# A change to a kernel

A Trainium2 kernel in raw Bass for eight cores. Each change is traced through the code before it is run; then its result is given, and at the end why.

## The inputs

From the reference program:

~~~python
kernel_name = 'mk_recurrent_d1_jaxref_2048_3e6a37'
~~~

The reference program's inputs, by name, type and shape, before any split over the cores:

~~~text
L0_attn_x: float32 [8, 2048, 2048]
L0_attn_Wq: float32 [2048, 4096]
L0_attn_Wk: float32 [2048, 1024]
L0_attn_Wv: float32 [2048, 512]
L0_attn_Wo: float32 [2048, 2048]
L0_attn_lq1: float32 [16, 128]
L0_attn_lq2: float32 [16, 128]
L0_attn_lk1: float32 [16, 128]
L0_attn_lk2: float32 [16, 128]
L0_attn_rms_w: float32 [128]
L0_ffn_w_up: float32 [4096, 2048]
L0_ffn_w_down: float32 [2048, 4096]
~~~

## The kernel

This version passes the check below. Parts that the changes do not touch are left out, as marked.

~~~python
import numpy as np
import ml_dtypes
import concourse.bass as bass
import concourse.mybir as mybir
from concourse.bass_utils import run_bass_kernel_spmd
from concourse.alu_op_type import AluOpType as AO
from contextlib import ExitStack
F32 = mybir.dt.float32
BF16 = mybir.dt.bfloat16
I8 = mybir.dt.int8
AF = mybir.ActivationFunctionType
AX = mybir.AxisListType.X
T = 2048
# ... lines 14 to 20 stand in the diff
NE = E // 128
NF2 = IFF // 128
NW_ELEM = float(E * IFF)
C0 = 1.0 / (127.0 ** 3 * 2048.0 * 64.0)
ISQ = float(1.0 / np.sqrt(128.0))
def _host_consts():
    th = 10000.0 ** (-np.arange(128, dtype=np.float64) / 128.0)
    ang = th[:, None] * np.arange(T, dtype=np.float64)[None, :]
    cos, sin = np.cos(ang), np.sin(ang)
    c_lo = np.concatenate([cos[0:64], cos[0:64]], 0).astype(np.float32)
    s_lo = np.concatenate([-sin[0:64], sin[0:64]], 0).astype(np.float32)
# ... lines 32 to 38 stand in the diff
    while v.max() > 0:
        par ^= (v & 1)
        v >>= 1
    h128 = np.where(par == 0, 1.0, -1.0)
    return {"c_lo": c_lo, "s_lo": s_lo, "c_hi": c_hi, "s_hi": s_hi, "tri": tri,
            "h128b": h128.astype(ml_dtypes.bfloat16),
# ... lines 45 to 51 stand in the diff
        b = h * 256
        cols += [b + 2 * j for j in range(64)] + [b + 2 * j + 1 for j in range(64)]
        cols += [b + 2 * j for j in range(64, 128)] + [b + 2 * j + 1 for j in range(64, 128)]
    return np.array(cols)
class Chain:
    def __init__(self, sem):
        self.sem, self.n = sem, 0
# ... lines 59 to 62 left out
def build_program():
# ... lines 64 to 69 left out
    wo = dt("wo", [E, E], F32, "ExternalInput")
    wupT = dt("wupT", [E, IFF], F32, "ExternalInput")
    wdnT = dt("wdnT", [IFF, E], F32, "ExternalInput")
    lqk = [dt(n, [128, 16], F32, "ExternalInput") for n in ("lq1", "lq2", "lk1", "lk2")]
# ... lines 74 to 87 stand in the diff
    qT_h = dt("qT_h", [128, H * 2 * T], BF16, "Internal")
    kT_h = dt("kT_h", [128, KVH * 2 * T], BF16, "Internal")
    v_h = dt("v_h", [128, KVH * T], BF16, "Internal")
    s_hbm = dt("s_hbm", [128, NE * T], BF16, "Internal")
    h2_h = dt("h2_h", [128, NF2 * T], F32, "Internal")
# ... lines 93 to 99 stand in the diff
        wsu_s = sbuf("wsu_s", [1, 1], F32)
        wsd_s = sbuf("wsd_s", [1, 1], F32)
# ... lines 102 to 115 stand in the diff
        _layernorm(nc, sem, dve, locals())
        _hadamard1(nc, sem, dve, locals())
        _project(nc, sem, dve, locals())
        with ExitStack() as pa:
            attT = pa.enter_context(nc.sbuf_tensor("attT", [128, H * T], BF16))
            _attention(nc, sem, dve, attT, locals())
            _wo(nc, sem, attT, locals())
# ... lines 123 to 128 left out
def _lambda(nc, sem, dve, g):
    loaded, mul, mm, ex, sub, rep = (sem("l_" + n) for n in
                                     ("ld", "mul", "mm", "ex", "sub", "rep"))
    with ExitStack() as ph:
        sb = lambda n, sh: ph.enter_context(nc.sbuf_tensor(n, sh, F32))
        pt = lambda n: ph.enter_context(nc.psum_tensor(n, [128, 512], F32))
        l = [sb(f"lam_l{i}", [128, 16]) for i in range(4)]
        row1, row2, lamrow = sb("row1", [1, 16]), sb("row2", [1, 16]), sb("lamrow", [1, 16])
        p0, p1, p2 = pt("p0"), pt("p1"), pt("p2")
        loads = [(g["tri_s"], g["trid"]), (g["h128b_s"], g["h128bd"]),
# ... lines 139 to 145 stand in the diff
                for d, s in loads:
                    e.dma_start(out=d[:, :], in_=s[:, :]).then_inc(loaded, 16)
            @blk.vector
            def _(e):
                e.wait_ge(loaded, 16 * len(loads))
                e.tensor_mul(l[0][:, :], l[0][:, :], l[2][:, :])
# ... lines 152 to 158 stand in the diff
                e.wait_ge(mul, 1)
                e.matmul(p0[0:1, 0:16], g["onc"][:, :], l[0][:, :], start=True, stop=True)
                e.matmul(p1[0:1, 0:16], g["onc"][:, :], l[1][:, :],
                         start=True, stop=True).then_inc(mm, 1)
                e.wait_ge(sub, 1)
                e.matmul(p2[:, 0:16], g["onr"][:, :], lamrow[:, :],
                         start=True, stop=True).then_inc(mm, 1)
            @blk.scalar
            def _(e):
                e.wait_ge(mm, 1)
# ... lines 169 to 175 stand in the diff
    wupT, wdnT = g["wupT"], g["wdnT"]
    tiles = [(wupT, r, c) for r in range(16) for c in range(2)] + \
            [(wdnT, r, 0) for r in range(32)]
    with ExitStack() as ph:
        sb = lambda n, sh: ph.enter_context(nc.sbuf_tensor(n, sh, F32))
        pt = lambda n: ph.enter_context(nc.psum_tensor(n, [128, 512], F32))
# ... lines 182 to 188 left out
        def load(e, par):
            for i in range(par, 64, 2):
# ... lines 191 to 193 left out
                e.dma_start(out=wst[par][:, :],
                            in_=w[r * 128:(r + 1) * 128,
                                  c * 2048:(c + 1) * 2048]).then_inc(ld[par], 16)
        with nc.Block() as blk:
            @blk.sync
            def _(e):
                load(e, 0)
            @blk.gpsimd
            def _(e):
                load(e, 1)
            @blk.vector
            def _(e):
# ... lines 206 to 210 left out
                for k in range(2):
                    e.reduce_sum(cols[k][:, :], acc[:, 32 * k:32 * k + 32],
                                 axis=AX).then_inc(col, 1)
                for k in range(2):
# ... lines 215 to 217 left out
                    e.reciprocal(rtmp[k][:, :], ws[k][:, :]).then_inc(rt, 1)
# ... lines 219 to 223 left out
            def _(e):
                for k in range(2):
                    e.wait_ge(col, k + 1)
                    e.matmul(pA[k][0:1, 0:1], g["onc"][:, :], cols[k][:, :],
                             start=True, stop=True).then_inc(mm, 1)
                for k in range(2):
                    e.wait_ge(rt, k + 1)
                    e.matmul(pC[k][:, 0:1], g["onr"][:, :], rtmp[k][:, :],
                             start=True, stop=True).then_inc(mm, 1)
            @blk.scalar
            def _(e):
                for k in range(2):
                    e.wait_ge(mm, 3 + k)
                    e.copy(out=rws[k][:, :], in_=pC[k][:, 0:1]).then_inc(rep, 1)
def _layernorm(nc, sem, dve, g):
    sq, vst, sr, xn, tp, cp = (sem("n_" + n) for n in ("sq", "var", "sd", "xn", "tp", "cp"))
    ld, sto = ([sem(f"n_{n}{i}") for i in range(2)] for n in ("ld", "st"))
    x, xnT_h = g["x"], g["xnT_h"]
    with ExitStack() as ph:
        sb = lambda n, sh, ty=F32: ph.enter_context(nc.sbuf_tensor(n, sh, ty))
        two = lambda n, sh, ty=F32: [sb(f"{n}{i}", sh, ty) for i in range(2)]
# ... lines 245 to 248 left out
        psT = [ph.enter_context(nc.psum_tensor(f"psT{i}", [128, 1024], BF16)) for i in range(4)]
        with nc.Block() as blk:
            @blk.sync
            def _(e):
                for t in range(16):
                    if t >= 2:
                        e.wait_ge(xn, t - 1)
                    e.dma_start(out=xt[t % 2][:, :],
                                in_=x[t * 128:(t + 1) * 128, :]).then_inc(ld[t % 2], 16)
            @blk.scalar
            def _(e):
                def copies(t):
# ... lines 261 to 263 left out
                    for f in range(16):
                        e.wait_ge(tp, 16 * t + f + 1)
                        e.copy(out=xstg[p][:, f * 128:(f + 1) * 128],
                               in_=psT[f % 4][:, 0:128]).then_inc(cp, 1)
# ... lines 268 to 299 left out
            def _(e):
                for t in range(16):
                    e.wait_ge(xn, t + 1)
                    for f in range(16):
                        n = 16 * t + f
                        if n >= 4:
                            e.wait_ge(cp, n - 3)
                        e.transpose(psT[f % 4][:, 0:128], xnbf[t % 2][:, f * 128:(f + 1) * 128],
                                    g["idn_s"][:, :]).then_inc(tp, 1)
            @blk.gpsimd
            def _(e):
                for t in range(16):
                    e.wait_ge(cp, 16 * (t + 1))
                    e.dma_start(out=xnT_h.rearrange("p (f t) -> p f t", f=16)[
                                    :, :, t * 128:(t + 1) * 128],
                                in_=xstg[t % 2][:, :].rearrange("p (f c) -> p f c", f=16)
                                ).then_inc(sto[t % 2], 16)
                for p in range(2):
                    e.wait_ge(sto[p], 16 * 8)
# ... lines 319 to 322 left out
        pairs = [(i, i | b) for i in range(nt) if not (i & b)]
# ... lines 324 to 348 left out
    mm, ev, bf, fold, tree, rep, qd = (
        sem("h_" + n) for n in ("mm", "ev", "bf", "fold", "tree", "rep", "q"))
# ... lines 351 to 354 left out
        sb = lambda n, sh, ty=F32: ph.enter_context(nc.sbuf_tensor(n, sh, ty))
# ... lines 356 to 412 left out
            def _(e):
                for tc in range(4):
                    if tc >= 2:
                        e.wait_ge(qd, tc - 1)
                    for f in range(16):
                        e.wait_ge(mm, 16 * tc + f + 1)
                        e.copy(out=W[(tc % 2) * 24 + f][:, :], in_=psH[f % 4][:, :]).then_inc(ev, 1)
# ... lines 420 to 453 left out
            def _(e):
                for tc in range(4):
                    e.wait_ge(qd, tc + 1)
                    for f in range(16):
                        e.dma_start(out=xq_h[:, f * T + tc * 512:f * T + (tc + 1) * 512],
                                    in_=qbf[tc % 2][:, f * 512:(f + 1) * 512]).then_inc(sto[tc % 2], 16)
                for b in range(2):
                    e.wait_ge(sto[b], 16 * 32)
def _project(nc, sem, dve, g):
# ... lines 463 to 468 left out
    qT_h, kT_h, v_h = g["qT_h"], g["kT_h"], g["v_h"]
    OTS = [("k", 0, 0), ("k", 0, 1), ("v", 0, 0)] + [("q", h, c) for h in range(4) for c in range(2)]
    with ExitStack() as ph:
        sb = lambda n, sh, ty=F32: ph.enter_context(nc.sbuf_tensor(n, sh, ty))
# ... lines 473 to 496 left out
        with nc.Block() as blk:
# ... lines 498 to 511 left out
            def _(e):
                def weights(gr):
# ... lines 514 to 526 left out
                    for o in range(8):
                        for ec in range(16):
                            col = gr * 1024 + o * 128
# ... lines 530 to 534 left out
                for gr, tc, kind, h, c, n, r in order():
# ... lines 536 to 544 left out
                    else:
                        e.wait_ge(rope, r + 1)
                        to, col = (kT_h, gr * 2 + c) if kind == "k" else (qT_h, (4 * gr + h) * 2 + c)
# ... lines 548 to 554 left out
            def _(e):
                nv = 0
                for gr, tc, kind, h, c, n, r in order():
                    p, xp = gr % 2, (gr * 4 + tc) % 2
                    if n % 44 == 0:
                        e.wait_ge(wl[p], 16 * 176 * (gr // 2 + 1))
                    if n % 11 == 0:
                        e.wait_ge(xl[xp], 16 * 16 * ((gr * 4 + tc) // 2 + 1))
                    if n >= 4:
                        e.wait_ge(ev, ev_total(n - 3))
                    w, col = {"k": (wkst[p], c * 2048), "v": (wvst[p], 0),
# ... lines 566 to 571 left out
                    if kind == "v":
                        e.wait_ge(ev, n + 1)
                        for i in range(4):
                            if nv >= 4:
                                e.wait_ge(vcp, nv - 3)
                            e.transpose(psV[i][:, 0:128], vbfb[:, i * 128:(i + 1) * 128],
                                        g["idn_s"][:, :]).then_inc(vtp, 1)
                            nv += 1
            @blk.scalar
            def _(e):
                nv = 0
                for gr, tc, kind, h, c, n, r in order():
                    e.wait_ge(mm, n + 1)
                    if kind == "v":
                        if nv:
                            e.wait_ge(vtp, nv)
                        e.copy(out=vbfb[:, :], in_=psP[n % 4][:, :]).then_inc(ev, 1)
                        for i in range(4):
# ... lines 590 to 592 left out
                            e.copy(out=vstg[i][:, :], in_=psV[i][:, 0:128]).then_inc(vcp, 1)
                            nv += 1
                    else:
# ... lines 596 to 600 left out
                        e.copy(out=Xs[b][64:128, :], in_=psP[n % 4][0:64, :]).then_inc(ev, 1)
            @blk.vector
            def _(e):
                e.wait_ge(tab, 16 * 4)
                for gr, tc, kind, h, c, n, r in order():
# ... lines 606 to 608 left out
                    sl = slice(tc * 512, (tc + 1) * 512)
                    e.wait_ge(ev, n + 1)
                    if r >= 3:
                        e.wait_ge(qst[b], 16 * (r // 3))
                    e.tensor_mul(m1b[b][:, :], Xc[b][:, :], ctab[c][:, sl])
# ... lines 614 to 869 stand in the diff
    sto = [sem(f"o_st{i}") for i in range(4)]
    wo, s_hbm = g["wo"], g["s_hbm"]
    with ExitStack() as ph:
        wost = [ph.enter_context(nc.sbuf_tensor(f"wost{i}", [128, 2048], BF16)) for i in range(3)]
        sstg = [ph.enter_context(nc.sbuf_tensor(f"sstg{i}", [128, 512], BF16)) for i in range(4)]
        psS = [ph.enter_context(nc.psum_tensor(f"psS{i}", [128, 512], F32)) for i in range(4)]
        with nc.Block() as blk:
# ... lines 877 to 911 left out
            def _(e):
                for n in range(64):
                    e.wait_ge(mm, n + 1)
                    if n >= 4:
                        e.wait_ge(sto[n % 4], 16 * (n // 4))
                    e.copy(out=sstg[n % 4][:, :], in_=psS[n % 4][:, :]).then_inc(ev, 1)
def _up(nc, sem, g):
# ... lines 919 to 922 left out
    with ExitStack() as ph:
        sb = lambda n, sh, ty=F32: ph.enter_context(nc.sbuf_tensor(n, sh, ty))
# ... lines 925 to 931 left out
        with nc.Block() as blk:
            @blk.sync
            def _(e):
                for f in range(16):
                    e.dma_start(out=xqs[:, f * T:(f + 1) * T],
                                in_=xq_h[:, f * T:(f + 1) * T]).then_inc(xl, 16)
                for o in range(NF2):
                    if o >= 3:
                        e.wait_ge(i8d, o - 2)
                    for ec in range(16):
                        e.dma_start(out=wstg[o % 3][:, ec * 128:(ec + 1) * 128],
                                    in_=wupT[ec * 128:(ec + 1) * 128, o * 128:(o + 1) * 128]
                                    ).then_inc(wl[o % 3], 16)
            @blk.scalar
            def _(e):
                def ternary(o):
# ... lines 948 to 950 left out
                    e.activation(i8sl[o % 3][:, :], wstg[o % 3][:, :], AF.Copy,
                                 scale=g["rwsu"][:, :]).then_inc(i8d, 1)
# ... lines 953 to 995 left out
            def _(e):
                for o in range(NF2):
                    for tc in range(4):
                        e.wait_ge(tt, 4 * o + tc + 1)
                        e.dma_start(out=h2_h[:, o * T + tc * 512:o * T + (tc + 1) * 512],
                                    in_=h2b[tc][:, :]).then_inc(sto[tc], 16)
                for tc in range(4):
                    e.wait_ge(sto[tc], 16 * 32)
def _hadamard2(nc, sem, dve, K2, g):
    ld, mm, ev, bf, fold, tree, rep, qd = (sem("g_" + n) for n in
                                           ("ld", "mm", "ev", "bf", "fold", "tree", "rep", "q"))
    h2_h, mrow1, betar, combo = g["h2_h"], g["mrow1"], g["betar"], g["combo"]
    with ExitStack() as ph:
        sb = lambda n, sh, ty=F32: ph.enter_context(nc.sbuf_tensor(n, sh, ty))
# ... lines 1010 to 1048 left out
            def _(e):
                for n in range(8 * NF2):
                    e.wait_ge(mm, n + 1)
                    e.copy(out=W[n % NF2][:, :], in_=psH[n % 4][:, 0:256]).then_inc(ev, 1)
# ... lines 1053 to 1088 left out
def _down(nc, sem, K2, g):
    brm, brc, wl, i8d, cl, mm, us, gs, sgd, tp, xa = (
        sem("d_" + n) for n in ("brm", "brc", "wl", "i8", "cl", "mm", "us", "gs", "sg", "tp",
                                "xa"))
    sl_, xl, sto = ([sem(f"d_{n}{i}") for i in range(2)] for n in ("sl", "xl", "st"))
    wdnT, s_hbm, x, out, betar = g["wdnT"], g["s_hbm"], g["x"], g["out"], g["betar"]
    with ExitStack() as ph:
        sb = lambda n, sh, ty=F32: ph.enter_context(nc.sbuf_tensor(n, sh, ty))
# ... lines 1097 to 1107 left out
        with nc.Block() as blk:
            @blk.sync
            def _(e):
                for o in range(16):
                    if o:
                        e.wait_ge(i8d, o)
                    for ec in range(32):
                        e.dma_start(out=wst2[:, ec * 128:(ec + 1) * 128],
                                    in_=wdnT[ec * 128:(ec + 1) * 128, o * 128:(o + 1) * 128]
                                    ).then_inc(wl, 16)
# ... lines 1118 to 1124 left out
                def turn(n):
                    b = n % 2
                    e.wait_ge(sgd, n + 1)
                    for i in range(4):
                        k = 4 * n + i
                        if k >= 3:
                            e.wait_ge(xa, k - 2)
                        e.transpose(psX[k % 3][:, 0:128], sgb[b][:, i * 128:(i + 1) * 128],
                                    g["idn_s"][:, :]).then_inc(tp, 1)
# ... lines 1134 to 1148 left out
            def _(e):
                def ternary(o):
# ... lines 1151 to 1153 left out
                    e.activation(i8s2[:, :], wst2[:, :], AF.Copy,
                                 scale=g["rwsd"][:, :]).then_inc(i8d, 1)
                for tc in range(4):
                    e.wait_ge(brm, tc + 1)
                    e.copy(out=brep[:, tc * 512:(tc + 1) * 512], in_=psB[:, :]).then_inc(brc, 1)
# ... lines 1159 to 1167 left out
            def _(e):
                def clip(o):
# ... lines 1170 to 1172 left out
                    e.tensor_scalar(tsl2[o % 2][:, :], i8s2[:, :], 1.0, -1.0,
                                    AO.min, AO.max).then_inc(cl, 1)
                def add_x(n):
# ... lines 1176 to 1179 left out
                    for i in range(4):
                        k = 4 * n + i
                        e.wait_ge(tp, k + 1)
# ... lines 1183 to 1186 left out
                for o in range(16):
                    if o + 1 < 16:
                        clip(o + 1)
                    for tc in range(4):
# ... lines 1191 to 1201 left out
                        if n >= 2:
                            e.wait_ge(tp, 4 * (n - 1))
# ... lines 1204 to 1231 left out
def _prep_inputs(L0_attn_x, L0_attn_Wq, L0_attn_Wk, L0_attn_Wv, L0_attn_Wo,
                 L0_attn_lq1, L0_attn_lq2, L0_attn_lk1, L0_attn_lk2,
                 L0_attn_rms_w, L0_ffn_w_up, L0_ffn_w_down):
    cons = _host_consts()
# ... lines 1236 to 1242 left out
    base = {
# ... lines 1244 to 1247 left out
        "lk2": np.ascontiguousarray(np.asarray(L0_attn_lk2, dtype=f32).T),
        "rmsw": np.ascontiguousarray(np.asarray(L0_attn_rms_w, dtype=f32).reshape(128, 1)),
        "c_lo": cons["c_lo"], "s_lo": cons["s_lo"],
        "c_hi": cons["c_hi"], "s_hi": cons["s_hi"],
# ... lines 1252 to 1258 stand in the diff
    for b in range(8):
        m = dict(base)
        m["x"] = np.ascontiguousarray(xs[b])
        in_maps.append(m)
# ... lines 1263 to 1272 left out
~~~

## The check

Each version is built for the chip and then run in the instruction-level simulator with its race detector on. The run must end, and the outputs must be finite and agree with the reference within bounds. A version can fail by a data race, a semaphore race, a deadlock, NaN or inf, wrong values, a read of memory that it has not written, or a refusal by the build. The simulator fills memory that was never written with NaN and refuses most reads of bytes that still belong to an earlier tile.

## Change 1, to the kernel above

~~~diff
--- before.py
+++ after.py
@@ -14,7 +14,7 @@
 E = 2048
 H = 16
 KVH = 4
-NEG = -1e30
+NEG = -1e34
 LAM = 0.8 - 0.6 * float(np.exp(-0.3 * 0))
 CR = 1.0 - LAM
 IFF = 4096
@@ -32,7 +32,7 @@
     c_hi = np.concatenate([cos[64:128], cos[64:128]], 0).astype(np.float32)
     s_hi = np.concatenate([-sin[64:128], sin[64:128]], 0).astype(np.float32)
     tri = np.where(np.arange(128)[None, :] > np.arange(128)[:, None],
-                   np.float32(NEG), np.float32(0.0)).astype(np.float32)
+                   NEG, 0.0).astype(ml_dtypes.bfloat16)
     ii, jj = np.meshgrid(np.arange(128), np.arange(128), indexing="ij")
     v = (ii & jj).astype(np.int64)
     par = np.zeros((128, 128), dtype=np.int64)
@@ -45,7 +45,9 @@
             "h128f": h128.astype(np.float32),
             "idn": np.eye(128).astype(ml_dtypes.bfloat16),
             "ones_r": np.ones((1, 128), dtype=np.float32),
-            "ones_c": np.ones((128, 1), dtype=np.float32)}
+            "ones_c": np.ones((128, 1), dtype=np.float32),
+            "ones": np.ones((128, 128), dtype=np.float32),
+            "epsidn": (128.0 * 1e-8 * np.eye(128)).astype(np.float32)}
 def _perm_cols(nheads):
     cols = []
     for h in range(nheads):
@@ -74,14 +76,15 @@
     rmswd = dt("rmsw", [128, 1], F32, "ExternalInput")
     cd = [dt("c_lo", [128, T], F32, "ExternalInput"), dt("c_hi", [128, T], F32, "ExternalInput")]
     sd = [dt("s_lo", [128, T], F32, "ExternalInput"), dt("s_hi", [128, T], F32, "ExternalInput")]
-    trid = dt("trid", [128, 128], F32, "ExternalInput")
+    trid = dt("trid", [128, 128], BF16, "ExternalInput")
     h128bd = dt("h128bd", [128, 128], BF16, "ExternalInput")
     h128fd = dt("h128fd", [128, 128], F32, "ExternalInput")
     idnd = dt("idnd", [128, 128], BF16, "ExternalInput")
     ones_rd = dt("ones_rd", [1, 128], F32, "ExternalInput")
     ones_cd = dt("ones_cd", [128, 1], F32, "ExternalInput")
     eps1d = dt("eps1d", [128, 1], F32, "ExternalInput")
-    eps2d = dt("eps2d", [128, 1], F32, "ExternalInput")
+    onesd = dt("onesd", [128, 128], F32, "ExternalInput")
+    epsidnd = dt("epsidnd", [128, 128], F32, "ExternalInput")
     out = dt("out", [T, E], F32, "ExternalOutput")
     xnT_h = dt("xnT_h", [128, NE * T], BF16, "Internal")
     xq_h = dt("xq_h", [128, NE * T], BF16, "Internal")
@@ -93,7 +96,7 @@
     with ExitStack() as st:
         sbuf = lambda n, sh, ty: st.enter_context(nc.sbuf_tensor(n, sh, ty))
         sem = lambda n: st.enter_context(nc.semaphore(n))
-        lamrep = sbuf("lamrep", [128, 16], F32)
+        neglam = sbuf("neglam", [128, 16], F32)
         rms_s = sbuf("rms_s", [128, 1], F32)
         rwsu = sbuf("rwsu", [128, 1], F32)
         rwsd = sbuf("rwsd", [128, 1], F32)
@@ -102,14 +105,15 @@
         combo = sbuf("combo", [1, 1], F32)
         mrow1 = sbuf("mrow1", [1, T], F32)
         betar = sbuf("betar", [1, T], F32)
-        tri_s = sbuf("tri_s", [128, 128], F32)
+        tri_s = sbuf("tri_s", [128, 128], BF16)
         h128b_s = sbuf("h128b_s", [128, 128], BF16)
         h128f_s = sbuf("h128f_s", [128, 128], F32)
         idn_s = sbuf("idn_s", [128, 128], BF16)
         onr = sbuf("onr", [1, 128], F32)
         onc = sbuf("onc", [128, 1], F32)
         eps1_s = sbuf("eps1_s", [128, 1], F32)
-        eps2_s = sbuf("eps2_s", [128, 1], F32)
+        ones_s = sbuf("ones_s", [128, 128], F32)
+        epsidn_s = sbuf("epsidn_s", [128, 128], F32)
         dve = Chain(sem("dve_own"))
         _lambda(nc, sem, dve, locals())
         _weight_means(nc, sem, dve, locals())
@@ -139,7 +143,7 @@
                  (g["h128f_s"], g["h128fd"]), (g["idn_s"], g["idnd"]),
                  (g["onr"], g["ones_rd"]), (g["onc"], g["ones_cd"]),
                  (g["rms_s"], g["rmswd"]), (g["eps1_s"], g["eps1d"]),
-                 (g["eps2_s"], g["eps2d"])] + list(zip(l, g["lqk"]))
+                 (g["ones_s"], g["onesd"]), (g["epsidn_s"], g["epsidnd"])] + list(zip(l, g["lqk"]))
         with nc.Block() as blk:
             @blk.sync
             def _(e):
@@ -152,7 +156,8 @@
                 e.tensor_mul(l[1][:, :], l[1][:, :], l[3][:, :]).then_inc(mul, 1)
                 e.wait_ge(ex, 1)
                 dve(e, e.tensor_sub(lamrow[:, :], row1[:, :], row2[:, :]))
-                e.tensor_scalar_add(lamrow[:, :], lamrow[:, :], float(LAM)).then_inc(sub, 1)
+                e.tensor_scalar(lamrow[:, :], lamrow[:, :], float(LAM), -1.0, AO.add,
+                                AO.mult).then_inc(sub, 1)
             @blk.tensor
             def _(e):
                 e.wait_ge(loaded, 16 * len(loads))
@@ -169,7 +174,7 @@
                 e.activation(row1[:, :], p0[0:1, 0:16], AF.Exp)
                 e.activation(row2[:, :], p1[0:1, 0:16], AF.Exp).then_inc(ex, 1)
                 e.wait_ge(mm, 2)
-                e.copy(out=g["lamrep"][:, :], in_=p2[:, 0:16]).then_inc(rep, 1)
+                e.copy(out=g["neglam"][:, :], in_=p2[:, 0:16]).then_inc(rep, 1)
 def _weight_means(nc, sem, dve, g):
     ld = [sem("w_ld0"), sem("w_ld1")]
     red, col, mm, rt, rep = (sem("w_" + n) for n in ("red", "col", "mm", "rt", "rep"))
@@ -614,256 +619,245 @@
                     dve(e, e.tensor_mul(Xs[b][:, :], Xs[b][:, :], stab[c][:, sl]))
                     e.tensor_add(qkst[b][:, :], m1b[b][:, :], Xs[b][:, :]).then_inc(rope, 1)
 def _attention(nc, sem, dve, attT, g):
-    ptd, msd, tad = (sem("a_" + n) for n in ("ptd", "msd", "tad"))
     kvl, ql = ([sem(f"a_{n}{i}") for i in range(2)] for n in ("kvl", "ql"))
-    emm, tpp, att, row, rpm = (sem("a_" + n) for n in ("emm", "tpp", "att", "row", "rpm"))
-    tri, dif, pn, evv, zer, ats, tau = (sem("a_" + n) for n in
-                                        ("tri", "dif", "pn", "evv", "zer", "ats", "tau"))
-    exs, exp2, evs, sqs, msc, tsq = (sem("a_" + n) for n in
-                                     ("exs", "exp2", "evs", "sqs", "msc", "tsq"))
+    en, ex = ([sem(f"a_{n}{c}") for c in range(2)] for n in ("en", "ex"))
+    dg, dif, ysd, dzd, tp, tv = (sem("a_" + n) for n in ("dg", "dif", "ysd", "dzd", "tp", "tv"))
+    av, ar, sqd, ss, lnd, rsd, atd = (sem("a_" + n) for n in
+                                      ("av", "ar", "sq", "ss", "ln", "rs", "at"))
     kT_h, qT_h, v_h, tri_s, idn_s = g["kT_h"], g["qT_h"], g["v_h"], g["tri_s"], g["idn_s"]
-    onr, onc = g["onr"], g["onc"]
+    NT, NM, SK = 256, 64, 2
     with ExitStack() as ph:
-        sb = lambda n, sh, ty=F32, **kw: ph.enter_context(nc.sbuf_tensor(n, sh, ty, **kw))
+        sb = lambda n, sh, ty=F32: ph.enter_context(nc.sbuf_tensor(n, sh, ty))
+        pt = lambda n, sh, ty=F32: ph.enter_context(nc.psum_tensor(n, sh, ty))
         kg = [sb(f"kg{i}", [128, 2 * T], BF16) for i in range(2)]
         vg = [sb(f"vg{i}", [128, T], BF16) for i in range(2)]
         qh = [sb(f"qh{i}", [128, 2 * T], BF16) for i in range(2)]
-        e0b, e1b = sb("e0b", [128, 2 * T], BF16), sb("e1b", [128, 2 * T], BF16)
-        Pf, Pb = sb("Pf", [128, T], BF16), sb("Pb", [128, 8 * T], BF16)
-        PT = sb("PT", [128, 16 * 512], BF16, is_transpose_dest=True)
-        A0, A1 = sb("A0", [128, 8]), sb("A1", [128, 8])
-        S0, S1, SZ, r0, lr1, r2 = (sb(n, [128, 2]) for n in ("S0", "S1", "SZ", "r0", "lr1", "r2"))
-        sqb, msb, taub = sb("sqb", [128, 512]), sb("msb", [128, 512]), sb("taub", [128, 512])
-        msrow, taurow = sb("msrow", [1, 512]), sb("taurow", [1, 1024])
-        pt = lambda n, sh, ty=F32: ph.enter_context(nc.psum_tensor(n, sh, ty))
-        psE0 = [pt(f"psE0{i}", [128, 512]) for i in range(2)]
-        psE1 = [pt(f"psE1{i}", [128, 512]) for i in range(2)]
-        psT4 = [pt(f"psT4{i}", [128, 1024], BF16) for i in range(2)]
-        psAt, psRo = pt("psAt", [128, 512]), pt("psRo", [128, 512])
-        pairs, odd, even, c0 = {}, {}, {}, [0, 0, 0]
-        for m in range(64):
-            for qs in range(4):
-                qt = 4 * (m % 4) + qs
-                pairs[m, qs], odd[m, qs], even[m, qs] = c0
-                c0 = [c0[0] + qt // 4 + 1, c0[1] + (qt + 1) // 2, c0[2] + (qt + 2) // 2]
-            pairs[m, 4], odd[m, 4], even[m, 4] = c0
-        n_sc = lambda k: k // 2
-        n_ve = lambda k: (k + 1) // 2
-        def evacuated(e, k):
-            if n_sc(k):
-                e.wait_ge(evs, n_sc(k))
-            if n_ve(k):
-                e.wait_ge(evv, n_ve(k))
-        def width(qt, kc):
-            return 512 if kc < qt // 4 else (qt % 4 + 1) * 128
-        def evac_list(m, qs):
-            qt = 4 * (m % 4) + qs
-            return [(kt, odd[m, qs] + i) for i, kt in enumerate(range(1, qt + 1, 2))]
+        eb = [[sb(f"eb{c}{i}", [128, T], BF16) for i in range(4 - c)] for c in range(2)]
+        P = [sb(f"P{i}", [128, T], BF16) for i in range(2)]
+        PT = [sb(f"PT{i}", [128, 16, 512], BF16) for i in range(2)]
+        Za, Zs, R, cf, Z2 = sb("Za", [128, 16]), sb("Zs", [128, 8]), sb("R", [128, 8]), \
+            sb("cf", [128, 4]), sb("Z2", [128, 4])
+        dz = [sb(f"dz{i}", [128, 512]) for i in range(2)]
+        araw = [sb(f"araw{i}", [128, 512]) for i in range(2)]
+        sqb = [sb(f"sqb{i}", [128, 512]) for i in range(2)]
+        lnb = sb("lnb", [128, 512])
+        rsb = [sb(f"rsb{i}", [128, 512]) for i in range(2)]
+        psE = [pt(f"psE{c}", [128, 1024]) for c in range(2)]
+        psT = [pt(f"psPT{i}", [128, 8, 128], BF16) for i in range(2)]
+        psAt, psSS = pt("psAt", [128, 512]), pt("psSS", [128, 512])
+        pieces, first = [], [0]
+        for t in range(NT):
+            qt = t % 16
+            pieces.append([(b, min(8, qt + 1 - b)) for b in range(0, qt + 1, 8)])
+            first.append(first[-1] + len(pieces[t]))
         with nc.Block() as blk:
             @blk.sync
             def _(e):
-                for m in range(64):
-                    h, qc = m // 4, m % 4
+                for h in range(16):
                     gr = h // 4
-                    if m % 16 == 0:
+                    if h % 4 == 0:
                         if gr >= 2:
-                            e.wait_ge(att, 16 * (gr - 1))
+                            e.wait_ge(av, 16 * (gr - 1))
                         p = gr % 2
-                        e.dma_start(out=kg[p][:, 0:T],
-                                    in_=kT_h[:, 2 * gr * T:(2 * gr + 1) * T]).then_inc(kvl[p], 16)
-                        e.dma_start(out=kg[p][:, T:2 * T],
-                                    in_=kT_h[:, (2 * gr + 1) * T:(2 * gr + 2) * T]).then_inc(kvl[p], 16)
+                        e.dma_start(out=kg[p][:, :],
+                                    in_=kT_h[:, 2 * gr * T:(2 * gr + 2) * T]).then_inc(kvl[p], 16)
                         e.dma_start(out=vg[p][:, :],
                                     in_=v_h[:, gr * T:(gr + 1) * T]).then_inc(kvl[p], 16)
-                    if qc == 0:
-                        if h >= 2:
-                            e.wait_ge(emm, pairs[4 * (h - 1), 0])
+                    if h >= 2:
+                        e.wait_ge(en[1], first[16 * (h - 1)])
+                    e.dma_start(out=qh[h % 2][:, :],
+                                in_=qT_h[:, 2 * h * T:(2 * h + 2) * T]).then_inc(ql[h % 2], 16)
+            @blk.tensor
+            def _(e):
+                def energies(t):
+                    h, qt = t // 16, t % 16
+                    kp, qp = kg[(h // 4) % 2], qh[h % 2]
+                    if qt == 0:
+                        e.wait_ge(ql[h % 2], 16 * (h // 2 + 1))
+                    if t % 64 == 0:
+                        e.wait_ge(kvl[(h // 4) % 2], 32 * (h // 8 + 1))
+                    for i, (b, nb) in enumerate(pieces[t]):
+                        n = first[t] + i
                         for c in range(2):
-                            e.dma_start(out=qh[h % 2][:, c * T:(c + 1) * T],
-                                        in_=qT_h[:, (2 * h + c) * T:(2 * h + c + 1) * T]
-                                        ).then_inc(ql[h % 2], 16)
-                    for qs in range(4):
-                        qt = 4 * qc + qs
-                        sl = (qc % 2) * 4 + qs
-                        e.wait_ge(pn, 4 * m + qs + 1)
+                            if n:
+                                e.wait_ge(ex[c], n)
+                            for b4 in range(0, nb, 4):
+                                k = min(4, nb - b4)
+                                col = c * T + (b + b4) * 128
+                                diag = b + b4 + k == qt + 1
+                                op = e.matmul(psE[c][:, b4 * 128:(b4 + k) * 128],
+                                              qp[:, c * T + qt * 128:c * T + (qt + 1) * 128],
+                                              kp[:, col:col + k * 128], start=True, stop=not diag)
+                                if diag:
+                                    op = e.matmul(psE[c][:, (b4 + k - 1) * 128:(b4 + k) * 128],
+                                                  idn_s[:, :], tri_s[:, :], start=False, stop=True)
+                            op.then_inc(en[c], 1)
+                def turn(t):
+                    for i, (b, nb) in enumerate(pieces[t]):
+                        n = first[t] + i
+                        e.wait_ge(ysd, t + 1)
+                        if n >= 2:
+                            e.wait_ge(tv, n - 1)
+                        for j in range(nb):
+                            op = e.transpose(psT[n % 2][:, j, :],
+                                             P[t % 2][:, (b + j) * 128:(b + j + 1) * 128],
+                                             idn_s[:, :])
+                        op.then_inc(tp, 1)
+                def values(m, part):
+                    gr, nk = m // 16, 4 * (m % 4) + 4
+                    lo, hi = nk * part // 3, nk * (part + 1) // 3
+                    if part == 0:
+                        e.wait_ge(tv, first[4 * m + 4])
                         if m:
-                            e.wait_ge(att, m)
-                        for kt in range(0, qt + 1, 2):
-                            e.dma_start_transpose(
-                                PT[:, kt * 512 + qs * 128:kt * 512 + (qs + 1) * 128],
-                                Pb[:, sl * T + kt * 128:sl * T + (kt + 1) * 128]).then_inc(ptd, 16)
-                    e.wait_ge(msc, m + 1)
-                    e.dma_start(out=msb[m:m + 1, :], in_=msrow[0:1, :]).then_inc(msd, 16)
-                e.wait_ge(msd, 16 * 64)
-                for s in range(32):
-                    e.wait_ge(tau, 1)
-                    if s:
-                        e.wait_ge(rpm, 2 * s)
-                    e.dma_start(out=taurow[0:1, :].rearrange("p (r c) -> p r c", r=2),
-                                in_=taub[2 * s:2 * s + 2, :]).then_inc(tad, 16)
-            @blk.tensor
-            def _(e):
-                for m in range(64):
+                            e.wait_ge(ar, m)
+                    for kt in range(lo, hi):
+                        q0 = max(0, kt - (nk - 4)) * 128
+                        op = e.matmul(psAt[:, q0:512], vg[gr % 2][:, kt * 128:(kt + 1) * 128],
+                                      PT[m % 2][:, kt, q0:512], start=(kt == 0), stop=(kt == nk - 1))
+                    if part == 2:
+                        op.then_inc(av, 1)
+                def sumsq(m):
+                    e.wait_ge(sqd, m + 1)
+                    e.wait_ge(dzd, 4 * (m + 1))
+                    if m:
+                        e.wait_ge(lnd, m)
+                    e.matmul(psSS[:, :], g["ones_s"][:, :], sqb[m % 2][:, :], start=True, stop=False)
+                    e.matmul(psSS[:, :], g["ones_s"][:, :], dz[m % 2][:, :],
+                             start=False, stop=True).then_inc(ss, 1)
+                energies(0)
+                for s in range(NT + 12):
+                    if s >= 3 and s - 3 < NT:
+                        turn(s - 3)
+                    m, part = divmod(s - 7, 4)
+                    if 0 <= m < NM:
+                        if part < 3:
+                            values(m, part)
+                        else:
+                            sumsq(m)
+                    if s + 1 < NT:
+                        energies(s + 1)
+            @blk.scalar
+            def _(e):
+                def first_exp(t):
+                    if t >= 4:
+                        e.wait_ge(ysd, t - 3)
+                    for i, (b, nb) in enumerate(pieces[t]):
+                        n = first[t] + i
+                        for c in range(2):
+                            e.wait_ge(en[c], n + 1)
+                            a = (t % 4) * 4 + 2 * i + c
+                            e.activation(eb[c][t % (4 - c)][:, b * 128:(b + nb) * 128],
+                                         psE[c][:, 0:nb * 128], AF.Exp, scale=ISQ,
+                                         accum_out=Za[:, a:a + 1]).then_inc(ex[c], 1)
+                def second_exp(t):
+                    ks, r = (t % 16 + 1) * 128, t % 4
+                    e.wait_ge(dif, t + 1)
+                    if t >= 2:
+                        e.wait_ge(tp, first[t - 1])
+                    if t >= 4:
+                        e.wait_ge(dzd, t - 3)
+                    e.activation(P[t % 2][:, 0:ks], eb[0][t % 4][:, 0:ks], AF.Exp,
+                                 scale=R[:, 2 * r:2 * r + 1],
+                                 accum_out=Z2[:, r:r + 1]).then_inc(ysd, 1)
+                def inv_rms(m):
+                    e.wait_ge(ss, m + 1)
+                    if m:
+                        e.wait_ge(rsd, m)
+                    e.activation(lnb[:, :], psSS[:, :], AF.Ln,
+                                 scale=1.0 / (128.0 * CR * CR)).then_inc(lnd, 1)
+                    if m >= 2:
+                        e.wait_ge(atd, m - 1)
+                    e.wait_ge(lnd, m + 1)
+                    e.activation(rsb[m % 2][:, :], lnb[:, :], AF.Exp,
+                                 scale=-0.5).then_inc(rsd, 1)
+                for s in range(NT + 12):
+                    if s < NT:
+                        first_exp(s)
+                    if s >= SK and s - SK < NT:
+                        second_exp(s - SK)
+                    m, part = divmod(s - 11, 4)
+                    if part == 0 and 0 <= m < NM:
+                        inv_rms(m)
+            @blk.vector
+            def _(e):
+                def combine(t):
+                    h, ks, r = t // 16, (t % 16 + 1) * 128, t % 4
+                    one, two, four = slice(r, r + 1), slice(2 * r, 2 * r + 2), 4 * r
+                    e0, e1 = eb[0][t % 4], eb[1][t % 3]
+                    e.wait_ge(ex[0], first[t + 1])
+                    e.wait_ge(ex[1], first[t + 1])
+                    z = Za[:, four:four + 2]
+                    if len(pieces[t]) == 2:
+                        dve(e, e.tensor_add(Zs[:, two], z, Za[:, four + 2:four + 4]))
+                        z = Zs[:, two]
+                    dve(e, e.reciprocal(R[:, two], z))
+                    dve(e, e.scalar_tensor_tensor(cf[:, one], R[:, 2 * r + 1:2 * r + 2],
+                                                  g["neglam"][:, h:h + 1], z[:, 0:1],
+                                                  AO.mult, AO.mult))
+                    dve(e, e.tensor_scalar(e1[:, 0:ks], e1[:, 0:ks], cf[:, one], None, AO.mult))
+                    e.wait_ge(dg, t + 1)
+                    e.tensor_add(e0[:, 0:ks], e0[:, 0:ks], e1[:, 0:ks]).then_inc(dif, 1)
+                def evacuate(t):
+                    m, q = t // 4, t % 4
+                    for i, (b, nb) in enumerate(pieces[t]):
+                        n = first[t] + i
+                        e.wait_ge(tp, n + 1)
+                        if m >= 2:
+                            e.wait_ge(av, m - 1)
+                        e.tensor_copy(PT[m % 2][:, b:b + nb, q * 128:(q + 1) * 128],
+                                      psT[n % 2][:, 0:nb, :]).then_inc(tv, 1)
+                def raw(m):
+                    e.wait_ge(av, m + 1)
+                    if m >= 2:
+                        e.wait_ge(sqd, m - 1)
+                    e.tensor_copy(araw[m % 2][:, :], psAt[:, :]).then_inc(ar, 1)
+                def normed(m):
                     h, qc = m // 4, m % 4
-                    gr = h // 4
-                    kp, qp = kg[gr % 2], qh[h % 2]
-                    if qc == 0:
-                        e.wait_ge(ql[h % 2], 32 * (h // 2 + 1))
-                    if m % 16 == 0:
-                        e.wait_ge(kvl[gr % 2], 48 * (gr // 2 + 1))
-                    for qs in range(4):
-                        qt = 4 * qc + qs
-                        for kc in range(qt // 4 + 1):
-                            n = pairs[m, qs] + kc
-                            cw = width(qt, kc)
-                            if n >= 2:
-                                e.wait_ge(exs, n - 1)
-                            e.matmul(psE0[n % 2][:, 0:cw], qp[:, qt * 128:(qt + 1) * 128],
-                                     kp[:, kc * 512:kc * 512 + cw], start=True, stop=True)
-                            e.matmul(psE1[n % 2][:, 0:cw], qp[:, T + qt * 128:T + (qt + 1) * 128],
-                                     kp[:, T + kc * 512:T + kc * 512 + cw],
-                                     start=True, stop=True).then_inc(emm, 1)
-                        sl = (qc % 2) * 4 + qs
-                        e.wait_ge(pn, 4 * m + qs + 1)
-                        for kt, k in evac_list(m, qs):
-                            if k >= 2:
-                                evacuated(e, k - 1)
-                            e.transpose(psT4[k % 2][:, 0:128],
-                                        Pb[:, sl * T + kt * 128:sl * T + (kt + 1) * 128],
-                                        idn_s[:, :]).then_inc(tpp, 1)
-                    e.wait_ge(ptd, 16 * even[m, 4])
-                    evacuated(e, odd[m, 4])
-                    e.wait_ge(zer, m + 1)
-                    if m:
-                        e.wait_ge(ats, m)
-                    for kt in range(4 * qc + 4):
-                        op = e.matmul(psAt[:, :], vg[gr % 2][:, kt * 128:(kt + 1) * 128],
-                                      PT[:, kt * 512:(kt + 1) * 512],
-                                      start=(kt == 0), stop=(kt == 4 * qc + 3))
-                    op.then_inc(att, 1)
-                    e.wait_ge(sqs, m + 1)
-                    if m:
-                        e.wait_ge(msc, m)
-                    e.matmul(psRo[0:1, :], onc[:, :], sqb[:, :], start=True,
-                             stop=True).then_inc(row, 1)
-                for r in range(64):
-                    if r % 2 == 0:
-                        e.wait_ge(tad, 16 * (r // 2 + 1))
-                    if r == 0:
-                        e.wait_ge(msc, 64)
-                    else:
-                        e.wait_ge(ats, 64 + r)
-                    e.matmul(psRo[:, :], onr[:, :], taurow[0:1, (r % 2) * 512:(r % 2 + 1) * 512],
-                             start=True, stop=True).then_inc(rpm, 1)
-            @blk.scalar
-            def _(e):
-                for m in range(64):
-                    qc = m % 4
-                    for qs in range(4):
-                        qt = 4 * qc + qs
-                        q = 4 * m + qs
-                        par = qt % 2
-                        if q >= 2:
-                            e.wait_ge(pn, q - 1)
-                        for kc in range(qt // 4 + 1):
-                            n = pairs[m, qs] + kc
-                            cw = width(qt, kc)
-                            if kc == qt // 4:
-                                e.wait_ge(tri, q + 1)
-                            else:
-                                e.wait_ge(emm, n + 1)
-                            o = par * T + kc * 512
-                            e.activation(e0b[:, o:o + cw], psE0[n % 2][:, 0:cw], AF.Exp, scale=ISQ,
-                                         accum_out=A0[:, par * 4 + kc:par * 4 + kc + 1])
-                            e.activation(e1b[:, o:o + cw], psE1[n % 2][:, 0:cw], AF.Exp, scale=ISQ,
-                                         accum_out=A1[:, par * 4 + kc:par * 4 + kc + 1]
-                                         ).then_inc(exs, 1)
-                        e.wait_ge(dif, q + 1)
-                        if q:
-                            e.wait_ge(pn, q)
-                        ks = (qt + 1) * 128
-                        e.activation(Pf[:, 0:ks], e0b[:, par * T:par * T + ks], AF.Exp,
-                                     accum_out=SZ[:, par:par + 1]).then_inc(exp2, 1)
-                        for kt, k in evac_list(m, qs):
-                            if k % 2 == 0:
-                                continue
-                            e.wait_ge(tpp, k + 1)
-                            if m:
-                                e.wait_ge(att, m)
-                            e.copy(out=PT[:, kt * 512 + qs * 128:kt * 512 + (qs + 1) * 128],
-                                   in_=psT4[k % 2][:, 0:128]).then_inc(evs, 1)
-                    e.wait_ge(att, m + 1)
-                    if m:
-                        e.wait_ge(row, m)
-                    e.activation(sqb[:, :], psAt[:, :], AF.Square).then_inc(sqs, 1)
-                    e.wait_ge(row, m + 1)
-                    if m:
-                        e.wait_ge(msd, 16 * m)
-                    e.copy(out=msrow[0:1, :], in_=psRo[0:1, :]).then_inc(msc, 1)
-                e.wait_ge(msd, 16 * 64)
-                e.activation(taub[0:64, :], msb[0:64, :], AF.Sqrt, scale=1.0 / (128.0 * CR * CR),
-                             bias=g["eps2_s"][0:64, :]).then_inc(tsq, 1)
-            @blk.vector
-            def _(e):
-                for m in range(64):
-                    h, qc = m // 4, m % 4
-                    for qs in range(4):
-                        qt = 4 * qc + qs
-                        q = 4 * m + qs
-                        par = qt % 2
-                        n = pairs[m, qs] + qt // 4
-                        cw = width(qt, qt // 4)
-                        one = slice(par, par + 1)
-                        e.wait_ge(emm, n + 1)
-                        e.tensor_add(psE0[n % 2][:, cw - 128:cw], psE0[n % 2][:, cw - 128:cw],
-                                     tri_s[:, :])
-                        e.tensor_add(psE1[n % 2][:, cw - 128:cw], psE1[n % 2][:, cw - 128:cw],
-                                     tri_s[:, :]).then_inc(tri, 1)
-                        nch = qt // 4 + 1
-                        e.wait_ge(exs, n + 1)
-                        e.reduce_sum(S0[:, one], A0[:, par * 4:par * 4 + nch], axis=AX)
-                        dve(e, e.reduce_sum(S1[:, one], A1[:, par * 4:par * 4 + nch], axis=AX))
-                        e.reciprocal(r0[:, one], S0[:, one])
-                        dve(e, e.reciprocal(lr1[:, one], S1[:, one]))
-                        dve(e, e.tensor_mul(lr1[:, one], lr1[:, one], g["lamrep"][:, h:h + 1]))
-                        sl = slice(par * T, par * T + (qt + 1) * 128)
-                        e.tensor_scalar(e1b[:, sl], e1b[:, sl], lr1[:, one], None, AO.mult)
-                        dve(e, e.tensor_scalar(e0b[:, sl], e0b[:, sl], r0[:, one], None, AO.mult))
-                        dve(e, e.tensor_sub(e0b[:, sl], e0b[:, sl], e1b[:, sl]))
-                        dg = slice(par * T + qt * 128, par * T + (qt + 1) * 128)
-                        e.tensor_add(e0b[:, dg], e0b[:, dg], tri_s[:, :]).then_inc(dif, 1)
-                        e.wait_ge(exp2, q + 1)
-                        dve(e, e.reciprocal(r2[:, one], SZ[:, one]))
-                        if m >= 2:
-                            e.wait_ge(att, m - 1)
-                        pb = ((qc % 2) * 4 + qs) * T
-                        e.tensor_scalar(Pb[:, pb:pb + (qt + 1) * 128], Pf[:, 0:(qt + 1) * 128],
-                                        r2[:, one], None, AO.mult).then_inc(pn, 1)
-                        for kt, k in evac_list(m, qs):
-                            if k % 2 == 1:
-                                continue
-                            e.wait_ge(tpp, k + 1)
-                            if m:
-                                e.wait_ge(att, m)
-                            e.tensor_copy(PT[:, kt * 512 + qs * 128:kt * 512 + (qs + 1) * 128],
-                                          psT4[k % 2][:, 0:128]).then_inc(evv, 1)
-                    zb = [(kt, qs) for kt in range(4 * qc + 4) for qs in range(4) if 4 * qc + qs < kt]
-                    if m:
-                        e.wait_ge(att, m)
-                    for kt, qs in zb:
-                        op = e.memset(PT[:, kt * 512 + qs * 128:kt * 512 + (qs + 1) * 128], 0.0)
-                    op.then_inc(zer, 1)
-                    e.wait_ge(sqs, m + 1)
-                    e.tensor_scalar(attT[:, h * T + qc * 512:h * T + (qc + 1) * 512], psAt[:, :],
-                                    g["rms_s"][:, :], None, AO.mult).then_inc(ats, 1)
-                e.wait_ge(tsq, 1)
-                e.reciprocal(taub[0:64, :], taub[0:64, :]).then_inc(tau, 1)
-                e.wait_ge(ats, 64)
-                for r in range(64):
-                    h, qc = r // 4, r % 4
-                    sl = slice(h * T + qc * 512, h * T + (qc + 1) * 512)
-                    e.wait_ge(rpm, r + 1)
-                    e.tensor_mul(attT[:, sl], attT[:, sl], psRo[:, :]).then_inc(ats, 1)
+                    e.wait_ge(rsd, m + 1)
+                    e.wait_ge(ar, m + 1)
+                    e.scalar_tensor_tensor(attT[:, h * T + qc * 512:h * T + (qc + 1) * 512],
+                                           araw[m % 2][:, :], g["rms_s"][:, :], rsb[m % 2][:, :],
+                                           AO.mult, AO.mult).then_inc(atd, 1)
+                for s in range(NT + 14):
+                    if s >= 3 and s - 3 < NT:
+                        evacuate(s - 3)
+                    m, part = divmod(s - 9, 4)
+                    if part == 0 and 0 <= m < NM:
+                        raw(m)
+                    m, part = divmod(s - 12, 4)
+                    if part == 0 and 0 <= m < NM:
+                        normed(m)
+                    if s < NT:
+                        combine(s)
+            @blk.gpsimd
+            def _(e):
+                def diagonal(t):
+                    qt = t % 16
+                    e.wait_ge(ex[0], first[t + 1])
+                    d = eb[0][t % 4][:, qt * 128:(qt + 1) * 128]
+                    e.tensor_tensor(d, d, tri_s[:, :], AO.add).then_inc(dg, 1)
+                def eps_diagonal(t):
+                    m, q, r = t // 4, t % 4, t % 4
+                    e.wait_ge(ysd, t + 1)
+                    if m >= 2:
+                        e.wait_ge(ss, m - 1)
+                    e.tensor_scalar(dz[m % 2][:, q * 128:(q + 1) * 128], g["epsidn_s"][:, :],
+                                    Z2[:, r:r + 1], Z2[:, r:r + 1],
+                                    AO.mult, AO.mult).then_inc(dzd, 1)
+                def squares(m):
+                    e.wait_ge(ar, m + 1)
+                    if m >= 2:
+                        e.wait_ge(ss, m - 1)
+                    e.tensor_tensor(sqb[m % 2][:, :], araw[m % 2][:, :], araw[m % 2][:, :],
+                                    AO.mult).then_inc(sqd, 1)
+                for s in range(NT + 14):
+                    if s < NT:
+                        diagonal(s)
+                    if s >= SK + 1 and s - SK - 1 < NT:
+                        eps_diagonal(s - SK - 1)
+                    m, part = divmod(s - 9, 4)
+                    if part == 0 and 0 <= m < NM:
+                        squares(m)
 def _wo(nc, sem, attT, g):
     mm, ev = sem("o_mm"), sem("o_ev")
     wl = [sem(f"o_wl{i}") for i in range(3)]
@@ -1252,7 +1246,7 @@
         "trid": cons["tri"], "h128bd": cons["h128b"], "h128fd": cons["h128f"],
         "idnd": cons["idn"], "ones_rd": cons["ones_r"], "ones_cd": cons["ones_c"],
         "eps1d": np.full((128, 1), 1e-5, dtype=f32),
-        "eps2d": np.full((128, 1), 1e-8 / (CR * CR), dtype=f32),
+        "onesd": cons["ones"], "epsidnd": cons["epsidn"],
     }
     xs = np.asarray(L0_attn_x, dtype=f32)
     in_maps = []
~~~

### Trace

1. Hunks, in order.
 - `NEG` becomes -1e34, and `tri` becomes bf16.
 - The constants `ones` and `epsidn` are added.
 - `trid` is BF16. `eps2d` gives way to `onesd` and `epsidnd`.
 - `lamrep` becomes `neglam` [128,16].
 - `tri_s` is bf16. `eps2_s` gives way to `ones_s` and `epsidn_s`, both [128,128] F32.
 - The `loads` list gains one entry.
 - The lambda row is added to and multiplied by -1, and its copy goes to `neglam`.
 - `_attention` is rewritten: tiles `eb`, `P`, `PT`, `Za`, `Zs`, `R`, `cf`, `Z2`, `dz`, `araw`, `sqb`, `lnb`, `rsb`; PSUM `psE`, `psT`, `psAt`, `psSS`; semaphores `en`, `ex`, `dg`, `dif`, `ysd`, `dzd`, `tp`, `tv`, `av`, `ar`, `sqd`, `ss`, `lnd`, `rsd`, `atd`.
 - The input map is renamed to match.

2. Constants and lambda. Each new tile is in `loads`, and the waits use `16 * len(loads)`, so the count follows the list. bf16 holds -1e34. `e.tensor_scalar(lamrow..., LAM, -1.0, AO.add, AO.mult)` gives -(LAM + difference), and `neglam` is copied after `mm` reaches 2. This closes.

3. Mask. Does the second matmul add onto the energies? The first has `start=True, stop=not diag`. The second writes the last 128 columns with `start=False`, in the same bank and after it on TensorE, whose matmuls complete in program order. For qt=15, the second piece has b=8, nb=8: b4=0 is one bank, b4=4 the next, and the mask lands in columns 896 to 1023. The written bits there were set by the first matmul, so it accumulates. The exponential of about -9e32 is 0. After the GpSimd add of `tri_s`, the second exponent's input is -1e34 times 1/z, still hugely negative. No NaN arises.

4. PSUM. `psE` is 2 × 4096 bytes, four banks; `psT` is 8·128·2 = 2048 bytes each, two banks; `psAt` and `psSS` are one each. That is exactly eight. GpSimd touches only SBUF operands. Legal.

5. `eb` reuse. Could `first_exp(t)` overwrite `eb[1][t % 3]` before `combine(t-3)` has read it? Its own wait is `ysd` ≥ t-3, covering only t-4. At Scalar step t-1, however, `second_exp(t-3)` waited for `dif` ≥ t-2. For t=3 that is `dif` ≥ 1, from `combine(0)`. `eb[0][t % 4]` is covered by `ysd` ≥ t-3. Closed by `e.wait_ge(dif, t + 1)`.

6. Transposes. `P[t % 2]` is rewritten after `tp` ≥ `first[t-1]`, so `turn(t-2)` has finished. `psT[n % 2]` waits for `tv` ≥ n-1. `Z2` slots wait for `dzd` ≥ t-3. `PT[m % 2]` is written after `av` ≥ m-1 and read after `tv` ≥ `first[4m+4]`.

7. Unwritten `PT`. With the zeroing memsets gone, are stale blocks read? For m=0, kt=2: q0=256, so only q=2,3 are read, and those tiles hold kt ≤ qt. kt=0 covers columns 0 to 511 and starts the group. The split for nk=4 is 0-1, 1-2, 2-4. The q0 term keeps the reads inside written blocks.

8. Deadlock. PE step s does `turn(s-3)`, needing Scalar's step s-1, whose `first_exp(s-1)` needs energies issued at PE step s-2. `dif` for s-3 is at Vector step s-3, and `dg` is at GpSimd step s-3. `sumsq(m)` at PE step 4m+10 needs `squares(m)` at GpSimd step 4m+9, which needs `raw(m)` at Vector step 4m+9, after `values(m,2)` at PE step 4m+9. `inv_rms(m)` is at Scalar step 4m+11 and `normed(m)` at Vector step 4m+12. Last, m=63: PE step 262 of 268, Vector step 264 of 270. No cycle.

9. Arithmetic. `cf` = -λ·z0/z1, so R0·(e0 + cf·e1) equals the former difference. P stays unnormalised by Z2. The sum of squares gains 128e-8·Z2² through `dz`, and Ln then Exp(-0.5) gives the inverse root with CR folded in. Equivalent. `lnb` is ordered by `lnd` ≥ m+1 and `rsd` ≥ m; `rsb` by `atd` ≥ m-1; `psSS` by `lnd` ≥ m; `psAt` by `ar` ≥ m.

10. SBUF, bytes per partition, phase tiles: `kg` 16384, `vg` 8192, `qh` 16384 (40960); `eb` 16384 + 12288 (69632); `P` 8192 (77824); `PT` 2·16384 (110592); `Za`, `Zs`, `R`, `cf`, `Z2` 64+32+32+16+16 = 160 (110752); `dz` 4096, `araw` 4096, `sqb` 4096 (123040); `lnb` 2048, `rsb` 4096 (129184). `attT` is live too: 16·2048·2 = 65536, giving 194720.

11. Persistent tiles, all printed: `neglam` 64; `rms_s`, `rwsu`, `rwsd`, `wsu_s`, `wsd_s`, `combo` 24; `mrow1` and `betar` 8192 each, because a one-partition tile still reserves its bytes on every partition; `tri_s`, `h128b_s`, `idn_s` 768; `h128f_s`, `onr`, `ones_s`, `epsidn_s` 2048; `onc`, `eps1_s` 8. Sum 19296. Total 214016 bytes, 209 KiB, before any alignment padding.

12. Does that fit? The Trainium skill's SBUF page gives 224 KiB active on trn2, less 16 KiB of DMA-descriptor scratch: about 208 KiB, 212992 bytes. The total is 1024 above that. The version before held, in the phase, 40960 + `e0b`/`e1b` 16384 + `Pf` 4096 + `Pb` 32768 + `PT` 16384 + 112 + 6144 + 6144 = 122992; with `attT` 65536 and persistent 18532 it came to 207060, under the limit. The growth of 6956 crosses it. The figure is stated as approximate, which leaves some doubt.

13. Weighing. Ordering, values and PSUM hold on the printed lines; the riskiest access, `eb[1][t % 3]`, is closed by `second_exp`'s wait on `dif`. The one finding is the space total, 1024 bytes past the stated usable size. It would be met at allocation, before any instruction runs. The forecast is a refusal by the build for lack of SBUF space.

Verdict before the run: the build refuses it (chance of passing: 42 in 100).

### Result

The version was refused by the build.

~~~text
AssertionError: ran out of SBUF while allocating tensor rsb1 (dt.float32[128, 512]); need 2048B, have 608B (base=228736, top=229344)
  line 1264, in kernel: nc = build_program()
  line 125, in build_program: _attention(nc, sem, dve, attT, locals())
  line 644, in _attention: rsb = [sb(f"rsb{i}", [128, 512]) for i in range(2)]
  line 630, in <lambda>: sb = lambda n, sh, ty=F32: ph.enter_context(nc.sbuf_tensor(n, sh, ty))
~~~

## Trying a fix

Steps 10 to 12 already found this fault: their phase total, with `attT` and the persistent tiles, exceeds SBUF. The message shows it at the last tile, `rsb1`: it needs 2048B, and base=228736 to top=229344 leaves 608B, so 1440 are missing. Folding the 2048-byte `lnb` into `rsb` supplies them.

~~~diff
--- before.py
+++ after.py
@@ -641,5 +641,4 @@
         araw = [sb(f"araw{i}", [128, 512]) for i in range(2)]
         sqb = [sb(f"sqb{i}", [128, 512]) for i in range(2)]
-        lnb = sb("lnb", [128, 512])
         rsb = [sb(f"rsb{i}", [128, 512]) for i in range(2)]
         psE = [pt(f"psE{c}", [128, 1024]) for c in range(2)]
@@ -762,12 +761,10 @@
                 def inv_rms(m):
                     e.wait_ge(ss, m + 1)
-                    if m:
-                        e.wait_ge(rsd, m)
-                    e.activation(lnb[:, :], psSS[:, :], AF.Ln,
-                                 scale=1.0 / (128.0 * CR * CR)).then_inc(lnd, 1)
                     if m >= 2:
                         e.wait_ge(atd, m - 1)
+                    e.activation(rsb[m % 2][:, :], psSS[:, :], AF.Ln,
+                                 scale=1.0 / (128.0 * CR * CR)).then_inc(lnd, 1)
                     e.wait_ge(lnd, m + 1)
-                    e.activation(rsb[m % 2][:, :], lnb[:, :], AF.Exp,
+                    e.activation(rsb[m % 2][:, :], rsb[m % 2][:, :], AF.Exp,
                                  scale=-0.5).then_inc(rsd, 1)
                 for s in range(NT + 12):
~~~

Without `lnb`, `rsb1` ends at 228736, leaving 608 bytes. The `atd` wait now precedes Ln, so `normed(m - 2)` has read the buffer; `lnd` orders the in-place Exp, and `normed(m)` still waits for `rsd`. The earlier `atd` wait adds no cycle. The remaining risks are later phases, whose tiles are partly left out while persistent tiles grew, and a race or wrong value that the refused build hid. The traced ordering makes passing likely. Chance of passing: 83 in 100.

The patched version passed the check.

The run confirms that the version fits and passes the check; it was not run on a chip. The patch cures the fault: `lnb` is gone and both `rsb` buffers stay. It gives up one overlap, since the Ln now waits for `atd` where only the Exp did. Dropping the `rsd` wait was tested only together with the other edits. The forecast's risk in later phases did not show.

## Why change 1 failed

The deciding rule is the allocator's and comes from the message: a tile must fit between the current base and the top. The Trainium skill's SBUF page, with 224 KiB less 16 KiB of DMA scratch, agrees approximately. Before the change the total of 207060 bytes lay under that limit. The growth of `PT` and `eb` was more than covered by dropping `Pb`. The second `P` and `sqb`, `dz`, `araw`, `lnb`, `rsb` and the persistent tiles did.

On a chip. The build refuses this version, so no program exists and nothing reaches a chip.

The trace in hindsight. Steps 10 to 12 decided it, and they hold. Step 12's doubt over the approximate limit is settled: the shortage was 1440 bytes, against the trace's 1024 before padding. The likely 384 bytes of padding and the 32 bytes by which top lies below 224 KiB account for the difference. The patched version keeps the rest of the new attention code, so its pass supports steps 3 to 9 for the shared lines.

To carry over. When a change adds or enlarges tiles, add every live tile in bytes per partition, including persistent one-partition rows and the enclosing `attT`, and compare with 224 KiB less the 16 KiB scratch, allowing for padding.
